# Gated long-convolution block followed by a multi-head top-2 mixture of experts

A Trainium2 kernel in Tile, and a series of changes to it. Each change is traced through the code, then its result is given.

The first phase builds a filter, convolves the normalized context with it through TensorE products against Hankel tiles, and gates the result with a two-layer MLP; a second MLP follows, with a routing job placed among its jobs. The stages of these jobs are Python generators which the loop over `jobs` steps alternately, with `conv` or the weight loads as a side generator. The second phase walks 256 steps of (i, q, e), running every expert on a stack of tokens, weighting it with its gate and summing into `comb`, while `pieces` feeds in the remaining routing, MLP and output work by weight. The products of the MLPs, the routing and the output projection use float32r high and low halves in three terms. Tile inserts all semaphores; pools are opened and closed in stack order on each side of SBUF, so later pools take bytes of closed ones.

## The inputs

The reference program's inputs, by name, type and shape:

~~~text
x: float32 [16, 256, 256]
ctx_1024: float32 [16, 120, 256]
g_xattn: float32 [1]
g_ffn: float32 [1]
L0_xattn_pe: float32 [512, 64]
L0_xattn_W_in: float32 [256, 256]
L0_xattn_b_in: float32 [256]
L0_xattn_g_ln: float32 [256]
L0_xattn_beta_ln: float32 [256]
L0_xattn_Wp1: float32 [64, 320]
L0_xattn_bp1: float32 [320]
L0_xattn_Wp2: float32 [320, 256]
L0_xattn_bp2: float32 [256]
L0_xattn_a: float32 [1]
L0_xattn_g1: float32 [256]
L0_xattn_be1: float32 [256]
L0_xattn_W1a: float32 [256, 512]
L0_xattn_b1a: float32 [512]
L0_xattn_W1b: float32 [512, 256]
L0_xattn_b1b: float32 [256]
L0_xattn_g2: float32 [256]
L0_xattn_be2: float32 [256]
L0_xattn_W2a: float32 [256, 512]
L0_xattn_b2a: float32 [512]
L0_xattn_W2b: float32 [512, 256]
L0_xattn_b2b: float32 [256]
L0_ffn_Wm: float32 [256, 256]
L0_ffn_bm: float32 [256]
L0_ffn_expert_emb: float32 [32, 16]
L0_ffn_W1: float32 [16, 32, 128]
L0_ffn_b1: float32 [16, 128]
L0_ffn_W2: float32 [16, 128, 32]
L0_ffn_b2: float32 [16, 32]
L0_ffn_Wo: float32 [256, 256]
L0_ffn_bo: float32 [256]
~~~

## The kernel

This version passes the check below.

~~~python
from contextlib import ExitStack
from functools import partial
from itertools import chain
import concourse.bass as bass
import concourse.tile as tile
from concourse import mybir
from concourse.masks import make_identity
from concourse._compat import with_exitstack
FP = mybir.dt.float32
FR = mybir.dt.float32r
I32 = mybir.dt.int32
AF = mybir.ActivationFunctionType
ALU = mybir.AluOpType
AX = mybir.AxisListType
PSUM = bass.MemoryType.PSUM
DRAM = bass.MemoryType.DRAM
P = 128
B, L, D = 16, 256, 256
S = 120
SH = S // 2
LF = 512
DPOS = 64
DP1 = DPOS + D
DFF = 2 * D
NM = DFF // P
H, HD, E, I = 8, 32, 16, 128
NT = B * L // P
NB = 8
TB = 512
EPS = 1e-5
PW = 320
CH = 8
NK = D // CH
KST = 3 * HD + 2
GE = 2
AHEAD = 3
LOG2E = 1.4426950408889634
MAGIC = 1.5 * 2**23 + 127
EXP2 = (-0.00132646, 0.00967162, -0.05550735, 0.2402224, -0.69314698)
NH = 4
N1 = 4
BY_SCALAR = 8, 0, 0
FINISH = 8 * 3 * D
ROUTE = 8 * P + 12 * TB + 7 * TB + 4 * P
MLP = 8 * P + 24 * TB + 12 * NM * D
IDLE = 2 * TB
SPARSE = 4
LAG = 2
LOAD = E + 2
LASTS = 28, 18
COLS, at = {}, 0
for name, n in (
    ("bp1", 3), ("bp2", 2), ("g1", 2), ("be1", 2), ("b1a", 4), ("g2", 2), ("be2", 2), ("b2a", 4),
    ("bm", 2), ("b2", 16), ("a", 1), ("g_xattn", 1), ("g_ffn", 1),
):
    COLS[name] = at
    at += n
NCOL = at
ROWS_Z = {n: i * D for i, n in enumerate(("b_in", "g_ln", "beta_ln"))}
ROWS = {n: i * D for i, n in enumerate(("b1b", "b2b", "bo"))}
NROW = 3 * D
@with_exitstack
def block_kernel(
    ctx: ExitStack, tc, x, ctx_t, pe_t, cols, rows_z, rows, W_in, Wp1, Wp2, W1a, W1b, W2a, W2b,
    Wm, emb, W1, b1, W2, Wo, out,
):
    nc = tc.nc
    dram = ctx.enter_context(tc.tile_pool(name="dram", bufs=1, space=DRAM))
    base = ctx.enter_context(tc.tile_pool(name="base", bufs=1))
    const = ctx.enter_context(tc.tile_pool(name="const", bufs=1))
    small = ctx.enter_context(tc.tile_pool(name="small", bufs=2))
    x_tiles = x.rearrange("(t p) d -> p t d", p=P)
    out_tiles = out.rearrange("(t p) d -> p t d", p=P)
    cv = const.tile([P, NCOL], FP, name="cv")
    ident = const.tile([P, P], FP, name="ident")
    rev = const.tile([P, E], FP, name="rev")
    Y = const.tile([P, NT, D], FP, name="Y")
    mv1 = const.tile([P, NT, 2], FP, name="mv1")
    mv2 = const.tile([P, NT, 2], FP, name="mv2")
    mv3 = const.tile([P, NT, 2], FP, name="mv3")
    def col(name, i=0, n=P):
        c = COLS[name] + i
        return cv[0:n, c : c + 1]
    def scalar(name, func):
        t = const.tile([P, 1], FP, name=f"s_{name}")
        nc.scalar.activation(t, col(name), func)
        return t
    def split(hi, lo, src, scale, eng=None):
        eng = eng or nc.vector
        eng.tensor_scalar(hi, src, scale, None, ALU.mult)
        nc.vector.scalar_tensor_tensor(lo, src, scale, hi.bitcast(FP), ALU.mult, ALU.subtract)
    def rsqrt_eps(name, v, n, parts=P, twice=False):
        m = 2 * n if twice else n
        ve, r, t = (
            small.tile([P, m], FP, name=f"{name}_{k}", tag=f"{name}_{k}")[0:parts]
            for k in ("ve", "r", "t")
        )
        nc.vector.tensor_scalar(ve[:, 0:n], v, EPS, None, ALU.add)
        if twice:
            nc.vector.tensor_scalar(ve[:, n:], v, 1 + EPS, EPS * EPS, ALU.mult, ALU.add)
        nc.vector.tensor_scalar(
            t.bitcast(I32), ve.bitcast(I32), 1, None, ALU.arith_shift_right
        )
        nc.vector.tensor_scalar(
            r.bitcast(I32), t.bitcast(I32), -1.0, float(0x5F3759DF), ALU.mult, ALU.add
        )
        for _ in range(3):
            nc.vector.scalar_tensor_tensor(t, r, -0.5, r, ALU.mult, ALU.mult)
            nc.vector.tensor_tensor(t, t, ve, ALU.mult)
            nc.vector.scalar_tensor_tensor(r, t, 1.5, r, ALU.add, ALU.mult)
        return r
    def stats(mv, i, src, parts=P):
        st = small.tile([P, 6], FP, name="bn", tag="bn", bufs=4)[0:parts]
        nc.vector.bn_stats(st, src)
        nc.vector.bn_aggr(mv[0:parts, i, :], st)
    def normed(dst, src, mv, t0, r, by_scalar):
        mean = mv[:, t0 : t0 + 4, 0]
        if by_scalar:
            off = small.tile([P, 4], FP, name="off", tag="off", bufs=4)
            nc.vector.scalar_tensor_tensor(off, mean, -1.0, r, ALU.mult, ALU.mult)
        for j in range(4):
            c = slice(j, j + 1)
            if by_scalar:
                nc.scalar.activation(
                    dst[:, j, :], src[:, j, :], AF.Identity, bias=off[:, c], scale=r[:, c]
                )
            else:
                nc.vector.tensor_scalar(
                    dst[:, j, :], src[:, j, :], mean[:, c], r[:, c], ALU.subtract, ALU.mult
                )
    def three(out, pairs):
        n = len(pairs)
        for i, ((l_hi, l_lo), (r_hi, r_lo)) in enumerate(pairs):
            for j, (l, r) in enumerate(((l_hi, r_hi), (l_hi, r_lo), (l_lo, r_hi))):
                nc.tensor.matmul(
                    out=out, lhsT=l, rhs=r, start=(i == 0 and j == 0),
                    stop=(i == n - 1 and j == 2),
                )
    def shift_through(ps, w, be, b, dst):
        for m in range(NM):
            for k in range(2):
                nc.tensor.matmul(
                    out=ps[:, m : m + 1], lhsT=w[:, k, bass.ts(m, P)], rhs=col(be, k),
                    start=(k == 0), stop=(k == 1),
                )
            yield
        c = COLS[b]
        nc.vector.tensor_tensor(dst, ps[:, 0:NM], cv[:, c : c + NM], ALU.add)
    def pair(pool, name, shape, bufs=1):
        return tuple(
            pool.tile(shape, FR, name=f"{name}_{k}", tag=f"{name}_{k}", bufs=bufs)
            for k in ("hi", "lo")
        )
    def turn(job, bank):
        job.nt = pair(base, "nt", [P, 2, TB])
        for k in range(2):
            ps = bank("turn")
            for j in range(4):
                nc.tensor.transpose(ps[:, bass.ts(j, P)], job.n[:, j, bass.ts(k, P)], ident)
            hi, lo = (t[:, k] for t in job.nt)
            nc.scalar.copy(hi, ps)
            nc.vector.tensor_tensor(lo, ps, hi.bitcast(FP), ALU.subtract)
            yield 4 * P
    def project(ps, job, w, m):
        hi, lo = job.nt
        c = bass.ts(m, P)
        three(ps, [((w[0][:, k, c], w[1][:, k, c]), (hi[:, k], lo[:, k])) for k in range(2)])
    def first(job, bank, w, b, bh, by_table):
        job.s = []
        for m in range(NM):
            ps = bank("first")
            project(ps, job, w, m)
            hi, lo = pair(s_in[0], "s", [P, TB], s_in[1])
            job.s.append((hi, lo))
            f = base.tile([P, TB], FP, name="silu", tag="silu", bufs=2)
            if by_table:
                nc.scalar.activation(hi, ps, AF.Silu, bias=b[:, m : m + 1])
                nc.scalar.activation(f, ps, AF.Silu, bias=b[:, m : m + 1])
            else:
                nc.scalar.activation(f, ps, AF.Tanh, bias=bh[:, m : m + 1], scale=0.5)
                nc.vector.tensor_scalar(f, f, 0.5, 0.5, ALU.mult, ALU.add)
                nc.vector.scalar_tensor_tensor(f, ps, b[:, m : m + 1], f, ALU.add, ALU.mult)
                nc.vector.tensor_copy(hi, f)
            eng = nc.vector if by_table and m >= NM // 2 else nc.gpsimd
            eng.tensor_tensor(lo, f, hi.bitcast(FP), ALU.subtract)
            yield 6 * TB
    def second(job, bank, v, done, wide):
        s = job.s
        def part(ps, j2, j, k, halves, whole):
            c = bass.ts(2 * j2 + j, P)
            for i, (l, r) in halves:
                nc.tensor.matmul(
                    out=ps[:, j, :], lhsT=s[k][l][:, c], rhs=v[r][:, k],
                    start=(k == 0 and i == 0 and not (whole and j)),
                    stop=(k == NM - 1 and i == 2 and not (whole and not j)),
                )
        halves = tuple(enumerate(((0, 0), (0, 1), (1, 0))))
        def two():
            return bank("second").rearrange("p (j d) -> p j d", j=2)
        if wide:
            both = [two(), two()]
            for k in range(NM):
                for h in (halves[:2], halves[2:]):
                    for j in range(4):
                        part(both[j // 2], j // 2, j % 2, k, h, True)
                if k < NM - 1:
                    yield
            for j2 in range(2):
                done(j2, both[j2])
            yield
            return
        for j2 in range(2):
            ps = two()
            for j in range(2):
                for k in range(NM):
                    part(ps, j2, j, k, halves, False)
                if j == 0:
                    yield 3 * NM * D
            done(j2, ps)
            yield 3 * NM * D
    class Mlp2:
        def __init__(self, i):
            self.i = i
        def norms(self):
            t0 = 4 * self.i
            for j in range(4):
                stats(mv2, t0 + j, Y[:, t0 + j, :])
            self.r = rsqrt_eps("r2", mv2[:, t0 : t0 + 4, 1], 4)
        def prep(self):
            t0 = 4 * self.i
            self.x = base.tile([P, 4, D], FP, name="xr", tag="xr")
            nc.sync.dma_start(self.x, x_tiles[:, t0 : t0 + 4, :])
            self.n = base.tile([P, 4, D], FP, name="n", tag="n")
            normed(self.n, Y[:, t0 : t0 + 4, :], mv2, t0, self.r, self.i < BY_SCALAR[1])
            nc.vector.scalar_tensor_tensor(
                self.x, Y[:, t0 : t0 + 4, :], tgx, self.x, ALU.mult, ALU.add
            )
            nc.gpsimd.tensor_tensor(
                self.x, self.x, tb2b.unsqueeze(1).to_broadcast([P, 4, D]), ALU.add
            )
        def first(self, bank):
            return first(self, bank, w2, b2f, b2h, self.i < 2)
        def second(self, bank):
            t0 = 4 * self.i
            def done(j2, ps):
                y = Y[:, t0 + 2 * j2 : t0 + 2 * j2 + 2, :]
                nc.vector.scalar_tensor_tensor(
                    y, ps, tgx, self.x[:, 2 * j2 : 2 * j2 + 2, :], ALU.mult, ALU.add
                )
                for j in (t0 + 2 * j2, t0 + 2 * j2 + 1):
                    stats(mv3, j, Y[:, j, :])
            return second(self, bank, v2, done, self.i < 2)
    def exp(d, y, m, p):
        nc.vector.tensor_scalar(y, d, LOG2E, -126.0, ALU.mult, ALU.max)
        nc.vector.tensor_scalar(m, y, MAGIC, None, ALU.add)
        nc.vector.scalar_tensor_tensor(y, m, MAGIC, y, ALU.subtract, ALU.subtract)
        nc.vector.tensor_scalar(m.bitcast(I32), m.bitcast(I32), 23, None, ALU.logical_shift_left)
        nc.vector.tensor_scalar(p, y, EXP2[0], EXP2[1], ALU.mult, ALU.add)
        nc.vector.tensor_tensor(p, p, y, ALU.mult)
        for c in EXP2[2:]:
            nc.vector.scalar_tensor_tensor(p, p, c, y, ALU.add, ALU.mult)
        nc.vector.scalar_tensor_tensor(y, p, 1.0, m, ALU.add, ALU.mult)
    NG = 4 * H
    grp = [P, NG, E]
    g_d = {}
    class Route:
        def __init__(self, i):
            self.i = i
        def norms(self):
            t0 = 4 * self.i
            self.r = rsqrt_eps("r3", mv3[:, t0 : t0 + 4, 1], 4)
        def prep(self):
            t0 = 4 * self.i
            y = Y[:, t0 : t0 + 4, :]
            self.n = base.tile([P, 4, D], FP, name="n", tag="n")
            normed(self.n, y, mv3, t0, self.r, self.i < BY_SCALAR[2])
            nc.gpsimd.tensor_tensor(y, y, tbo.unsqueeze(1).to_broadcast([P, 4, D]), ALU.add)
        def first(self, bank):
            self.t = pair(route, "t", [P, 2, TB])
            self.td = dram.tile([2, 2, HD, 4, TB], FP, name="t_d", tag="t_d", bufs=2)
            for q in range(2):
                hi, lo = (t[:, q] for t in self.t)
                ps = bank("first")
                project(ps, self, wm, q)
                nc.scalar.activation(hi, ps, AF.Identity, bias=col("bm", q))
                nc.vector.scalar_tensor_tensor(
                    lo, ps, col("bm", q), hi.bitcast(FP), ALU.add, ALU.subtract
                )
                for k, t in enumerate((hi, lo)):
                    nc.sync.dma_start(
                        self.td[q, k].rearrange("r h t -> h r t"), t.bitcast(FP)
                    )
                yield 6 * TB
        def second(self, bank):
            ps = bank("second")
            pairs = [((bd[0][:, q], bd[1][:, q]), tuple(t[:, q] for t in self.t)) for q in range(2)]
            three(ps, pairs)
            lgt = route.tile([P, TB], FP, name="gt", tag="gt")
            nc.scalar.copy(lgt, ps)
            lg = bank("turn")
            for j in range(4):
                nc.tensor.transpose(lg[:, bass.ts(j, P)], lgt[:, bass.ts(j, P)], ident)
            lg = lg.rearrange("p (j q n) -> p j q n", j=4, q=2)
            lg = lg.rearrange("p j q (g e) -> p (j q g) e", e=E)
            def t3(name):
                return route.tile(grp, FP, name=name, tag=name)
            def t2(name):
                return small.tile([P, NG], FP, name=name, tag=name)
            def wide(t):
                return t.unsqueeze(2).to_broadcast(grp)
            top = t2("top")
            nc.vector.tensor_reduce(top, lg, AX.X, ALU.max)
            d = t3("d")
            nc.vector.tensor_tensor(d, lg, wide(top), ALU.subtract)
            yield 7 * TB
            c, one = t3("c"), t3("one")
            ex = t3("ex")
            if self.i:
                exp(d, ex, c, one)
                yield
            else:
                nc.scalar.activation(ex, d, AF.Exp)
            revb = rev.unsqueeze(1).to_broadcast(grp)
            nc.vector.scalar_tensor_tensor(c, d, 0.0, revb, ALU.is_equal, ALU.mult)
            k1 = t2("k1")
            nc.vector.tensor_reduce(k1, c, AX.X, ALU.max)
            nc.vector.tensor_tensor(one, c, wide(k1), ALU.is_equal)
            yield
            nc.vector.scalar_tensor_tensor(d, one, -3e38, d, ALU.mult, ALU.add)
            nc.vector.tensor_reduce(top, d, AX.X, ALU.max)
            nc.vector.tensor_tensor(c, d, wide(top), ALU.is_equal)
            yield
            nc.vector.tensor_tensor(c, c, revb, ALU.mult)
            nc.vector.tensor_reduce(k1, c, AX.X, ALU.max)
            yield
            total = t2("total")
            nc.vector.tensor_reduce(total, ex, AX.X, ALU.add)
            rden = t2("rden")
            nc.vector.reciprocal(rden, total)
            nc.vector.tensor_tensor(d, c, wide(k1), ALU.is_equal)
            nc.gpsimd.tensor_tensor(one, one, d, ALU.add)
            nc.gpsimd.tensor_tensor(ex, ex, one, ALU.mult)
            nc.gpsimd.tensor_tensor(ex, ex, wide(rden), ALU.mult)
            self.ex = ex
            yield
            yield
        def last(self, bank):
            ex = self.ex
            ps = bank("turn")
            for j in range(4):
                nc.tensor.transpose(
                    ps[:, bass.ts(j, P)],
                    ex[:, 8 * j : 8 * j + 8, :].rearrange("p h e -> p (h e)"), ident,
                )
            gt = route.tile([P, TB], FP, name="gt", tag="gt")
            nc.vector.tensor_copy(gt, ps)
            gd = dram.tile([P, TB], FP, name="g_d", tag="g_d", bufs=2)
            nc.sync.dma_start(gd, gt)
            g_d[self.i] = gd
            yield 4 * P
    def some(gen, n=1):
        for _ in range(n):
            next(gen, None)
    def load_stacks(i, td):
        for q in range(2):
            t = stacks[(2 * i + q) % 3]
            for part, n in ((0, 2), (2 * HD, 1)):
                src = bass.AP(
                    tensor=td.tensor, offset=td.offset + 2 * q * HD * 4 * TB,
                    ap=[[4 * TB, n * HD], [1, 4 * TB]],
                )
                nc.sync.dma_start(
                    t[part : part + n * HD].rearrange("p h t -> p (h t)").bitcast(FP), src
                )
    with ExitStack() as ph:
        banks = {
            name: ph.enter_context(tc.tile_pool(name=f"b_{name}", bufs=2, space=PSUM))
            for name in ("turn", "first", "second", "conv")
        }
        def bank(name):
            return banks[name].tile([P, TB], FP, name=f"b_{name}", tag=f"b_{name}")
        early = ph.enter_context(tc.tile_pool(name="early", bufs=2, side="right"))
        s_in = early, NM + 2
        cst = ph.enter_context(ExitStack())
        conv_p = cst.enter_context(tc.tile_pool(name="conv_p", bufs=1, side="right"))
        front_st = ph.enter_context(ExitStack())
        front = front_st.enter_context(tc.tile_pool(name="front", bufs=1))
        zn = conv_p.tile([S, (D + 1) * B], FP, name="zn")
        w1 = tuple(early.tile([P, 2, DFF], FR, name=f"w1_{k}", bufs=1) for k in ("hi", "lo"))
        v1 = tuple(early.tile([P, NM, D], FR, name=f"v1_{k}", bufs=1) for k in ("hi", "lo"))
        filt_d = dram.tile([D, 2 * PW], FP, name="filt_d")
        xs, hankel = {}, {}
        bc = early.tile([P, NROW], FP, name="bc", bufs=1)
        def row(name):
            return bc[:, ROWS[name] : ROWS[name] + D]
        def load_x(i):
            xs[i] = early.tile([P, 4, D], FP, name="xb", tag="xb", bufs=3)
            queue = nc.gpsimd if 2 <= i <= N1 else nc.sync
            queue.dma_start(xs[i], x_tiles[:, 4 * i : 4 * i + 4, :])
        def hank_tile():
            return conv_p.tile([P, CH * L], FP, name="hk", tag="hk", bufs=NH)
        def load_hankel(n):
            t = hank_tile()[0:S].rearrange("p (c l) -> p c l", c=CH)
            for par in range(2):
                src = bass.AP(
                    tensor=filt_d.tensor,
                    offset=filt_d.offset + n * CH * 2 * PW + par * PW,
                    ap=[[1, SH], [2 * PW, CH], [1, L]],
                )
                nc.sync.dma_start(t[par * SH : (par + 1) * SH], src)
            hankel[n] = t
        def staged(src, k, n, queue):
            t = early.tile([P, 4 * D], FP, name="stage", tag="stage", bufs=2)
            t = t.rearrange("p (k n) -> p k n", n=n)[:, 0:k]
            queue.dma_start(t, src)
            return t
        f1, f2, f3 = hank_tile(), hank_tile(), hank_tile()
        s1 = f1[:, 0 : 3 * LF].rearrange("p (m l) -> p m l", m=3)
        window = f1[:, 3 * LF :]
        pe_sb = f2[0:DPOS, 0:LF]
        wp1 = f2[0:DPOS, LF : LF + DP1]
        wp2 = f2[:, LF + DP1 : LF + DP1 + 3 * D].rearrange("p (m d) -> p m d", m=3)
        nc.sync.dma_start(cv, cols)
        nc.sync.dma_start(pe_sb, pe_t)
        nc.sync.dma_start(wp1, Wp1)
        nc.sync.dma_start(wp2[:, 0:2, :], Wp2[0 : 2 * P, :].rearrange("(c p) n -> p c n", p=P))
        nc.sync.dma_start(wp2[0:DPOS, 2, :], Wp2[2 * P : DP1, :])
        w_in = front.tile([P, 2, D], FP, name="w_in")
        nc.scalar.dma_start(w_in, W_in.rearrange("(c p) n -> p c n", p=P))
        ctx_r = ctx_t.rearrange("(c p) n -> p c n", p=P)
        ctx_sb = [
            f3[:, 8 * S * g : 8 * S * (g + 1)].rearrange("p (c n) -> p c n", c=2)
            for g in range(2)
        ]
        ctx_sb += [front.tile([P, 2, 4 * S], FP, name=f"ctx_sb{g}") for g in (2, 3)]
        def load_ctx(g):
            nc.scalar.dma_start(ctx_sb[g], ctx_r[:, :, bass.ts(g, 4 * S)])
        load_ctx(0)
        bz = front.tile([P, 3 * D], FP, name="bz")
        nc.scalar.dma_start(bz, rows_z.partition_broadcast(P))
        load_x(0)
        for g in (1, 2, 3):
            load_ctx(g)
        w1a = staged(W1a.rearrange("(c p) n -> p c n", p=P), 2, DFF, nc.sync)
        nc.scalar.dma_start(bc, rows.partition_broadcast(P))
        w1b = staged(W1b.rearrange("(c p) n -> p c n", p=P), NM, D, nc.sync)
        load_x(1)
        for t, step, start in ((window, 1, 0), (rev, -1, E)):
            nc.gpsimd.iota(
                t, pattern=[[step, t.shape[1]]], base=start, channel_multiplier=0,
                allow_small_or_imprecise_dtypes=True,
            )
        make_identity(nc, ident)
        ones = front.tile([P, 8 * TB // P], FR, name="ones")
        nc.gpsimd.memset(ones.bitcast(FP), 1.0)
        nc.scalar.copy(ones, ones.bitcast(FP))
        unit = dram.tile([P, 8 * TB // P], FP, name="unit")
        nc.scalar.dma_start(unit, ones.bitcast(FP))
        pick = front.tile([S, S], FP, name="pick")
        nc.gpsimd.memset(pick, 0.0)
        nc.gpsimd.memset(pick[0:1], 1.0)
        nc.gpsimd.memset(zn[:, D * B :], 0.0)
        filt = front.tile([P, 2, 2, PW], FP, name="filt")
        nc.gpsimd.memset(filt, 0.0)
        ea = scalar("a", AF.Exp)
        tgx = scalar("g_xattn", AF.Tanh)
        tgf = scalar("g_ffn", AF.Tanh)
        nea = const.tile([P, 1], FP, name="nea")
        nc.vector.tensor_scalar(nea, ea, -1.0, None, ALU.mult)
        nc.scalar.activation(window, window, AF.Exp, scale=nea)
        for m, n in enumerate((P, P, DPOS)):
            ps = bank("first")
            nc.tensor.matmul(
                out=ps[0:n], lhsT=wp1[:, m * P : m * P + n], rhs=pe_sb, start=True, stop=True
            )
            nc.scalar.activation(s1[0:n, m, :], ps[0:n], AF.Silu, bias=col("bp1", m, n))
        for c in range(2):
            ps = bank("first")
            for m, n in enumerate((P, P, DPOS)):
                nc.tensor.matmul(
                    out=ps, lhsT=wp2[0:n, m, bass.ts(c, P)], rhs=s1[0:n, m, :],
                    start=(m == 0), stop=(m == 2),
                )
            for par in range(2):
                nc.vector.scalar_tensor_tensor(
                    filt[:, c, par, SH - 1 + par : SH - 1 + par + LF // 2],
                    ps.rearrange("p (m r) -> p r m", r=2)[:, par, :],
                    col("bp2", c),
                    window.rearrange("p (m r) -> p r m", r=2)[:, par, :],
                    ALU.add, ALU.mult,
                )
            nc.sync.dma_start(
                filt_d[bass.ts(c, P), :], filt[:, c].rearrange("p r w -> p (r w)")
            )
        for n in range(NH):
            load_hankel(n)
        zn3 = zn[:, 0 : D * B].rearrange("s (d b) -> s b d", b=B)
        four = [S, 4, D]
        def zrow(name):
            o = ROWS_Z[name]
            return bz[0:S, o : o + D].unsqueeze(1)
        def context(g, between):
            z = front.tile([S, 4, D], FP, name="z", tag="z", bufs=2)
            mvz = small.tile([P, 4, 2], FP, name="mvz", tag="mvz")
            pz = []
            for j2 in range(2):
                ps = bank("conv" if j2 else "second").rearrange("p (j d) -> p j d", j=2)
                pz.append(ps)
                for j in range(2):
                    for k in range(2):
                        nc.tensor.matmul(
                            out=ps[0:S, j, :], lhsT=ctx_sb[g][:, k, bass.ts(2 * j2 + j, S)],
                            rhs=w_in[:, k, :], start=(k == 0), stop=False,
                        )
                    nc.tensor.matmul(
                        out=ps[0:S, j, :], lhsT=pick, rhs=bz[0:S, 0:D], start=False, stop=True
                    )
                    stats(mvz, 2 * j2 + j, ps[0:S, j, :], S)
                if between is not None:
                    some(between)
            rz = rsqrt_eps("rz", mvz[0:S, :, 1], 4, S)
            off = small.tile([P, 4], FP, name="offz", tag="offz")[0:S]
            nc.vector.scalar_tensor_tensor(off, mvz[0:S, :, 0], -1.0, rz, ALU.mult, ALU.mult)
            for j in range(4):
                nc.scalar.activation(
                    z[:, j, :], pz[j // 2][0:S, j % 2, :], AF.Identity, bias=off[:, j : j + 1],
                    scale=rz[:, j : j + 1],
                )
            eng = nc.gpsimd if g % 2 == 0 else nc.vector
            eng.tensor_tensor(z, z, zrow("g_ln").to_broadcast(four), ALU.mult)
            eng.tensor_tensor(
                zn3[:, 4 * g : 4 * g + 4, :], z, zrow("beta_ln").to_broadcast(four), ALU.add
            )
        done_k = 0
        done_b = 0
        class Mlp1:
            def __init__(self, i):
                self.i = i
            def norms(self):
                i = self.i
                if i + 1 < NB and i + 1 not in xs:
                    load_x(i + 1)
                self.x = xb = xs.pop(i)
                t0 = 4 * i
                for j in range(4):
                    stats(mv1, t0 + j, xb[:, j, :])
                var = mv1[:, t0 : t0 + 4, 1]
                self.r = rsqrt_eps("r1", var, 4, twice=True)
            def prep(self):
                i, t0, xb, both = self.i, 4 * self.i, self.x, self.r
                self.n = early.tile([P, 4, D], FP, name="n1", tag="n1")
                normed(self.n, xb, mv1, t0, both[:, 4:8], i >= BY_SCALAR[0])
                normed(xb, xb, mv1, t0, both[:, 0:4], True)
                nc.gpsimd.tensor_tensor(
                    xb, xb, row("b1b").unsqueeze(1).to_broadcast([P, 4, D]), ALU.add
                )
            def first(self, bank):
                return first(self, bank, w1, b1f, None, True)
            def second(self, bank):
                def done(j2, ps):
                    nonlocal done_b
                    xb = self.x[:, 2 * j2 : 2 * j2 + 2, :]
                    t = 4 * self.i + 2 * j2
                    y = Y[:, t : t + 2, :]
                    d = done_k * CH
                    if d:
                        nc.vector.tensor_tensor(
                            xb[:, :, 0:d], ps[:, :, 0:d], xb[:, :, 0:d], ALU.add
                        )
                        nc.gpsimd.tensor_tensor(
                            y[:, :, 0:d], xb[:, :, 0:d], y[:, :, 0:d], ALU.mult
                        )
                    if d < D:
                        nc.vector.tensor_tensor(y[:, :, d:], ps[:, :, d:], xb[:, :, d:], ALU.add)
                    done_b += 1
                return second(self, bank, v1, done, True)
        y4 = Y.rearrange("p (b h) d -> p h b d", h=2)
        turned = {}
        def conv_mm(k):
            hk = hankel.pop(k)
            ps = bank("conv").rearrange("p (g l) -> p g l", g=2)
            for g in range(2):
                for c in range(4):
                    d = k * CH + 4 * g + c
                    nc.tensor.matmul(
                        out=ps[bass.ts(c, 2 * B), g, :], lhsT=zn[:, d * B : (d + 2) * B],
                        rhs=hk[:, 4 * g + c, :], start=True, stop=True,
                    )
            t = conv_p.tile([P, 2, L], FP, name="cvs", tag="cvs", bufs=2)
            nc.scalar.copy(t, ps)
            turned[k] = t
            if k + NH < NK:
                load_hankel(k + NH)
        def conv_turn(k):
            nonlocal done_k
            t = turned.pop(k)
            ps = bank("turn")
            for h in range(2):
                for g in range(2):
                    nc.tensor.transpose(
                        ps[:, bass.ts(2 * h + g, P)], t[:, g, bass.ts(h, P)], ident
                    )
            v = ps.rearrange("p (h d b) -> p h b d", h=2, d=CH)
            b = done_b
            for h in range(2):
                y = y4[:, h, :, bass.ts(k, CH)]
                if b:
                    nc.vector.tensor_tensor(y[:, 0:b], v[:, h, 0:b], y[:, 0:b], ALU.mult)
                if b < B:
                    nc.vector.tensor_copy(y[:, b:], v[:, h, b:B])
            done_k += 1
        def conv():
            for k in range(NK):
                conv_mm(k)
                if k:
                    conv_turn(k - 1)
                yield
            conv_turn(NK - 1)
            yield
        b1f, b2f, b2h = (const.tile([P, NM], FP, name=n) for n in ("b1f", "b2f", "b2h"))
        def folded(t, g, be, b, w, f):
            for _ in shift_through(bank("first"), t, be, b, f):
                yield
            for k in range(2):
                split(w[0][:, k], w[1][:, k], t[:, k], col(g, k))
        m0 = Mlp1(0)
        fold = folded(w1a, "g1", "be1", "b1a", w1, b1f)
        context(0, None)
        m0.norms()
        m0.prep()
        context(1, fold)
        context(2, fold)
        some(fold)
        for _ in turn(m0, bank):
            pass
        context(3, None)
        nc.scalar.copy(v1[0], w1b)
        nc.gpsimd.tensor_tensor(v1[1], w1b, v1[0].bitcast(FP), ALU.subtract)
        for _ in m0.first(bank):
            pass
        tb2b = const.tile([P, D], FP, name="tb2b")
        nc.vector.tensor_scalar(tb2b, row("b2b"), tgx, None, ALU.mult)
        tbo = const.tile([P, D], FP, name="tbo")
        nc.vector.tensor_scalar(tbo, row("bo"), tgf, None, ALU.mult)
        front_st.close()
        late = ctx.enter_context(tc.tile_pool(name="late", bufs=1))
        w2 = pair(late, "w2", [P, 2, DFF])
        v2 = pair(late, "v2", [P, NM, D])
        def halves(parts, src):
            nc.scalar.copy(parts[0], src)
            nc.gpsimd.tensor_tensor(parts[1], src, parts[0].bitcast(FP), ALU.subtract)
        def early_weights():
            t = staged(W2a.rearrange("(c p) n -> p c n", p=P), 2, DFF, nc.gpsimd)
            yield from folded(t, "g2", "be2", "b2a", w2, b2f)
            nc.vector.tensor_scalar(b2h, b2f, 0.5, None, ALU.mult)
            yield
            t = staged(W2b.rearrange("(c p) n -> p c n", p=P), NM, D, nc.gpsimd)
            halves(v2, t)
            yield
        def late_weights():
            for t in stacks:
                nc.sync.dma_start(
                    t[3 * HD : KST].rearrange("p h t -> p (h t)").bitcast(FP),
                    unit.rearrange("(r p) c -> r (p c)", r=2),
                )
            t = staged(Wm.rearrange("(c p) n -> p c n", p=P), 2, D, nc.sync)
            halves(wm, t)
            t = early.tile([P, 4 * D], FP, name="stage", tag="stage", bufs=2)
            t = t.rearrange("p (q c) -> p q c", c=P)[:, 0:2]
            nc.gpsimd.memset(t, 0.0)
            for q in range(2):
                for g in range(4):
                    nc.sync.dma_start(t[bass.ts(g, HD), q, bass.ts(4 * q + g, E)], emb)
            halves(bd, t)
            yield
            for q in range(2):
                ee = slice(8 * q, 8 * q + 8)
                t = early.tile([P, 4 * D], FP, name="stage", tag="stage", bufs=2)
                t = t.rearrange("p (e i) -> p e i", i=I)[0:KST]
                for g in range(3):
                    nc.sync.dma_start(t[bass.ts(g, HD)], W1[ee].rearrange("e h i -> h e i"))
                for k in range(2):
                    nc.sync.dma_start(
                        t[3 * HD + k : 3 * HD + k + 1], b1[ee].unsqueeze(0)
                    )
                w = wst[0:KST, ee]
                nc.scalar.copy(w, t)
                low = slice(2 * HD, KST)
                nc.gpsimd.tensor_tensor(w[low], t[low], w[low].bitcast(FP), ALU.subtract)
                top = slice(3 * HD, 3 * HD + 1)
                nc.scalar.copy(w[top], t[top])
                yield
            t = staged(Wo.rearrange("(c p) n -> p c n", p=P), 2, D, nc.sync)
            halves(wo, t)
            nc.sync.dma_start(w2s, W2.rearrange("e i o -> i e o"))
            yield
        jobs = [m0] + [Mlp1(i) for i in range(1, NB)]
        for n, job in ((N1 + 1, Mlp2(0)), (N1 + 4, Route(0)), (N1 + 5, Mlp2(1))):
            jobs.insert(n, job)
        route0 = jobs[N1 + 4]
        side, weights = conv(), early_weights()
        since, every = 0, 1
        def mixed(gen, n=9):
            nonlocal since
            for _ in range(n):
                if next(gen, gen) is gen:
                    break
                since += 1
                if since % every == 0:
                    some(side)
                some(weights)
        jobs[1].norms()
        jobs[1].prep()
        for n, job in enumerate(jobs):
            nxt = jobs[n + 1 : n + 3]
            soon = nxt[1] if len(nxt) > 1 else None
            here = isinstance(soon, Mlp1) or (isinstance(soon, Mlp2) and n >= N1)
            if here:
                soon.norms()
            ahead = nxt[0].first(bank) if nxt else iter(())
            rest = job.second(bank)
            mixed(rest, 1)
            if nxt:
                mixed(turn(nxt[0], bank))
            for gen in (rest, ahead, rest, ahead):
                mixed(gen, 1)
            mixed(rest)
            if n == N1 - 1:
                some(side, NK + 1)
                cst.close()
                late2 = ctx.enter_context(tc.tile_pool(name="late2", bufs=1))
                route = ctx.enter_context(tc.tile_pool(name="route", bufs=1))
                wm = pair(late2, "wm", [P, 2, D])
                bd = pair(late2, "bd", [P, 2, P])
                wst = late2.tile([P, E, I], FR, name="wst")
                wo = pair(late2, "wo", [P, 2, D])
                w2s = late2.tile([I, E, HD], FP, name="w2s")
                stacks = [late2.tile([P, 4, TB], FR, name=f"stack{k}") for k in range(3)]
                side, every = late_weights(), SPARSE
            if soon:
                if not here:
                    soon.norms()
                soon.prep()
            mixed(ahead)
            if n == N1 + 3:
                load_stacks(0, route0.td)
            if n == N1 + 5:
                mixed(route0.last(bank))
        some(side, 9)
    with ExitStack() as ph:
        sums = ph.enter_context(ExitStack())
        def open_banks(**bufs):
            return {
                name: sums.enter_context(tc.tile_pool(name=name, bufs=n, space=PSUM))
                for name, n in bufs.items()
            }
        pools = open_banks(hps=2, eo=2, aux=2)
        exps = ph.enter_context(tc.tile_pool(name="exps", bufs=1, side="right"))
        s_in = exps, NM
        combs, gates = {}, {}
        def bank(name):
            pool = pools.get("aux", pools["eo"])
            return pool.tile([P, TB], FP, name="aux", tag="eo" if pool is pools["eo"] else "aux")
        def load_gates(n):
            per = 2 * E // GE
            i, q, e = n // per, n % per // (E // GE), n % (E // GE) * GE
            t = exps.tile([P, GE, TB], FP, name="gates", tag="gates", bufs=4)
            src = bass.AP(
                tensor=g_d[i].tensor, offset=g_d[i].offset + (4 * q * E + e) * TB,
                ap=[[E * TB, 4], [0, HD], [1, GE * TB]],
            )
            nc.sync.dma_start(t.rearrange("p e t -> p (e t)"), src)
            gates[n] = t
        last = None
        def in_order(first, *others):
            nonlocal last
            with ExitStack() as st:
                if last is not None:
                    st.enter_context(tc.issue_after(last.ins))
                last = first()
            with tc.high_priority():
                for f in others:
                    with tc.issue_after(last.ins):
                        last = f()
        def hidden(i, q, e, g2):
            st = stacks[(2 * i + q) % 3]
            ps = pools["hps"].tile([I, 2, TB], FP, name="hps", tag="hps")
            def product(g):
                return nc.tensor.matmul(
                    out=ps[:, g, :], lhsT=wst[0:KST, e, :], rhs=st[0:KST, 2 * g2 + g, :],
                    start=True, stop=True,
                )
            in_order(*(partial(product, g) for g in range(2)))
            t = exps.tile([I, 2, TB], FP, name="hid", tag="hid", bufs=6)
            nc.scalar.activation(t, ps, AF.Gelu)
            return t
        def combine(n, i, q, e, hid):
            gs = gates[n // GE][:, e % GE, :]
            if e % GE == GE - 1:
                gates.pop(n // GE)
            eo = pools["eo"].tile([P, TB], FP, name="eo", tag="eo")
            def product(g):
                return nc.tensor.matmul(
                    out=eo[bass.ts(g, HD)], lhsT=w2s[:, e, :], rhs=hid[g // 2][:, g % 2, :],
                    start=True, stop=True,
                )
            in_order(*(partial(product, g) for g in range(4)))
            if e == 0:
                combs[i, q] = exps.tile([P, TB], FP, name="comb", tag="comb", bufs=2)
            comb = combs[i, q]
            to = comb if e == 0 else exps.tile([P, TB], FP, name="part", tag="part", bufs=2)
            nc.vector.scalar_tensor_tensor(to, eo, col("b2", e), gs, ALU.add, ALU.mult)
            if e:
                nc.gpsimd.tensor_tensor(comb, comb, to, ALU.add)
            if e == E - 1:
                high, low = combs[i, q] = pair(exps, "split", [P, TB], 2)
                nc.vector.tensor_copy(high, comb)
                eng = nc.gpsimd if i + 1 < NB else nc.vector
                eng.tensor_tensor(low, comb, high.bitcast(FP), ALU.subtract)
        def finish(i):
            comb = [combs.pop((i, q)) for q in range(2)]
            for j2 in range(2):
                t0 = 4 * i + 2 * j2
                ps = bank("second").rearrange("p (j d) -> p j d", j=2)
                for j in range(2):
                    c = bass.ts(2 * j2 + j, P)
                    three(ps[:, j, :], [
                        (tuple(t[:, c] for t in comb[q]), (wo[0][:, q], wo[1][:, q]))
                        for q in range(2)
                    ])
                yy = Y[:, t0 : t0 + 2, :]
                nc.vector.scalar_tensor_tensor(yy, ps, tgf, yy, ALU.mult, ALU.add)
                nc.sync.dma_start(out_tiles[:, t0 : t0 + 2, :], yy)
                yield FINISH // 2
        def pieces(i):
            if i:
                yield from finish(i - 1)
            beside = iter(())
            if i + 1 < NB:
                job = routes[i + 1] = Route(i + 1)
                job.norms()
                job.prep()
                yield from turn(job, bank)
                yield from job.first(bank)
                gates_of = job.second(bank)
                yield next(gates_of)
                beside = chain(gates_of, job.last(bank))
            if i + 2 < NB:
                job = Mlp2(i + 2)
                job.norms()
                job.prep()
                for w in chain(turn(job, bank), job.first(bank), job.second(bank)):
                    yield w + (next(beside, None) or 0)
            for w in beside:
                yield w or IDLE
        routes = {0: route0}
        per = 2 * E
        steps = [(i, q, e) for i in range(NB) for q in range(2) for e in range(E)]
        for n in range(AHEAD):
            load_gates(n)
        hids = {n: [hidden(*steps[n], g2) for g2 in range(2)] for n in range(LAG)}
        for n, step in enumerate(steps):
            i, s = n // per, n % per
            if n == (NB - 2) * per + LASTS[-1]:
                sums.close()
                pools = open_banks(hps=3, eo=2)
            if s == 0:
                todo, used = pieces(i), 0
                whole = FINISH * (i > 0)
                if i + 1 < NB:
                    whole += ROUTE + (MLP if i + 2 < NB else 4 * IDLE)
            more = n + LAG < len(steps)
            if more:
                hids[n + LAG] = [hidden(*steps[n + LAG], 0)]
            while used * LASTS[i >= NB - 2] < whole * (s + 1):
                w = next(todo, None)
                if w is None:
                    break
                used += w
            if s == LOAD and i + 1 < NB:
                load_stacks(i + 1, routes[i + 1].td)
            combine(n, *step, hids.pop(n))
            if more:
                hids[n + LAG].append(hidden(*steps[n + LAG], 1))
            if n % GE == GE - 1 and n // GE + AHEAD < len(steps) // GE:
                load_gates(n // GE + AHEAD)
        some(finish(NB - 1), 3)
def kernel(**inputs):
    import numpy as np
    import concourse.bacc as bacc
    from concourse.bass_utils import run_bass_kernel_spmd
    given = {k: np.asarray(v) for k, v in inputs.items()}
    xa = {k[len("L0_xattn_") :]: v for k, v in given.items() if k.startswith("L0_xattn_")}
    ff = {k[len("L0_ffn_") :]: v for k, v in given.items() if k.startswith("L0_ffn_")}
    cols = np.zeros((P, NCOL), np.float32)
    def put(name, v):
        v = v.reshape(-1, v.shape[-1]) if v.ndim > 1 else v.reshape(-1, min(P, v.shape[0]))
        cols[: v.shape[1], COLS[name] : COLS[name] + v.shape[0]] = v.T
    put("bp1", xa["bp1"][: 2 * P])
    cols[: DP1 - 2 * P, COLS["bp1"] + 2] = xa["bp1"][2 * P :]
    for name in ("bp2", "g1", "be1", "b1a", "g2", "be2", "b2a"):
        put(name, xa[name])
    put("bm", ff["bm"])
    put("b2", np.tile(ff["b2"], (1, P // HD)))
    rows_z = np.concatenate([xa[k] for k in ("b_in", "g_ln", "beta_ln")])
    rows = np.concatenate([xa["b1b"], xa["b2b"], ff["bo"]])
    for name, v in (("a", xa["a"]), ("g_xattn", given["g_xattn"]), ("g_ffn", given["g_ffn"])):
        cols[:, COLS[name]] = v
    order = [2 * (SH - 1 - p) + par for par in range(2) for p in range(SH)]
    args = {
        "x": given["x"].reshape(B * L, D),
        "ctx_t": given["ctx_1024"][:, order, :].transpose(2, 0, 1).reshape(D, B * S),
        "pe_t": xa["pe"].T,
        "cols": cols,
        "rows_z": rows_z,
        "rows": rows,
        **{k: xa[k] for k in ("W_in", "Wp1", "Wp2", "W1a", "W1b", "W2a", "W2b")},
        "Wm": ff["Wm"],
        "emb": ff["expert_emb"],
        "W1": ff["W1"],
        "b1": ff["b1"],
        "W2": ff["W2"],
        "Wo": ff["Wo"],
    }
    nc = bacc.Bacc("TRN2", target_bir_lowering=False, num_devices=1)
    arrays, aps = {}, []
    for name, a in args.items():
        a = np.ascontiguousarray(a)
        arrays[f"in_{name}"] = a
        aps.append(
            nc.dram_tensor(
                f"in_{name}", a.shape, mybir.dt.from_np(a.dtype), kind="ExternalInput"
            ).ap()
        )
    aps.append(nc.dram_tensor("out_0", (B * L, D), FP, kind="ExternalOutput").ap())
    with tile.TileContext(nc, schedule_with_timeline_sim=True) as tc:
        block_kernel(tc, *aps)
    r = run_bass_kernel_spmd(nc, [arrays], core_ids=[0])
    return r.results[0]["out_0"].reshape(B, L, D)
~~~

## The check

Each version is built for the chip and then run in the instruction-level simulator with its race detector on. The run must end, and the outputs must be finite and agree with the reference within bounds. A version can fail by a data race (a PSUM bank conflict among them), a semaphore race, a deadlock, NaN or inf, wrong values, a read of memory that it has not written, or a refusal by the build. The simulator fills memory that was never written with NaN and refuses most reads of bytes that still belong to an earlier tile. Tile gives a tile its slot at its first write; tiles of one tag take their slots in the order in which the code first writes them, while other ready work may be reordered; a deadlock over slots is found when the kernel is built.

## Change 1, to the kernel above

~~~diff
--- before.py
+++ after.py
@@ -44,7 +44,6 @@
 ROUTE = 8 * P + 12 * TB + 7 * TB + 4 * P
 MLP = 8 * P + 24 * TB + 12 * NM * D
 IDLE = 2 * TB
-SPARSE = 4
 LAG = 2
 LOAD = E + 2
 LASTS = 28, 18
@@ -699,15 +698,11 @@
             jobs.insert(n, job)
         route0 = jobs[N1 + 4]
         side, weights = conv(), early_weights()
-        since, every = 0, 1
         def mixed(gen, n=9):
-            nonlocal since
             for _ in range(n):
                 if next(gen, gen) is gen:
                     break
-                since += 1
-                if since % every == 0:
-                    some(side)
+                some(side)
                 some(weights)
         jobs[1].norms()
         jobs[1].prep()
@@ -736,7 +731,7 @@
                 wo = pair(late2, "wo", [P, 2, D])
                 w2s = late2.tile([I, E, HD], FP, name="w2s")
                 stacks = [late2.tile([P, 4, TB], FR, name=f"stack{k}") for k in range(3)]
-                side, every = late_weights(), SPARSE
+                side = late_weights()
             if soon:
                 if not here:
                     soon.norms()
~~~

The change drops `SPARSE` and the `since`/`every` counter, so that `mixed` advances `side`, and with it `late_weights`, on every step instead of every fourth. Two things are to be checked: whether the two `stage` slots are released in the order in which `late_weights` first writes its tiles, and whether `wm`, `bd`, `wst` and `stacks` are written only after earlier holders of their bytes are finished.

`late_weights` takes five `stage` tiles: `Wm`, `bd`, `W1` twice, `Wo`. Each is loaded or cleared, and all its readers follow before the next tile of the tag: `halves`, or for `W1` the two `nc.scalar.copy` calls and the `nc.gpsimd.tensor_tensor`. Those readers write single tiles and need no later `stage` tile. The earlier holders `W2a` and `W2b` belong to `early_weights`, which has six yields, and job 0 alone gives ten `mixed` steps. Each third tile therefore waits only on readers earlier in the code, whatever the stepping rate.

`late2` and `route` lie on bytes of the closed `front` and `conv_p`. `front_st.close()` follows all four `context` calls. `conv` has 32 yields in its loop and one after `conv_turn(NK - 1)`, and `some(side, NK + 1)` asks 33 times before `cst.close()`. Every reader of `zn`, `hk` and `cvs` is thus traced before `side = late_weights()`, and the new writes wait on them. The four steps of `late_weights` end in job 4, while `wm` is first read in job 7 and `bd` in job 8.

Verdict: it passes the check.

Result: the version passed the check.

## Change 2, to the kernel above

~~~diff
--- before.py
+++ after.py
@@ -317,7 +317,6 @@
             ex = t3("ex")
             if self.i:
                 exp(d, ex, c, one)
-                yield
             else:
                 nc.scalar.activation(ex, d, AF.Exp)
             revb = rev.unsqueeze(1).to_broadcast(grp)
@@ -325,11 +324,10 @@
             k1 = t2("k1")
             nc.vector.tensor_reduce(k1, c, AX.X, ALU.max)
             nc.vector.tensor_tensor(one, c, wide(k1), ALU.is_equal)
-            yield
             nc.vector.scalar_tensor_tensor(d, one, -3e38, d, ALU.mult, ALU.add)
+            yield
             nc.vector.tensor_reduce(top, d, AX.X, ALU.max)
             nc.vector.tensor_tensor(c, d, wide(top), ALU.is_equal)
-            yield
             nc.vector.tensor_tensor(c, c, revb, ALU.mult)
             nc.vector.tensor_reduce(k1, c, AX.X, ALU.max)
             yield
@@ -357,7 +355,7 @@
             gd = dram.tile([P, TB], FP, name="g_d", tag="g_d", bufs=2)
             nc.sync.dma_start(gd, gt)
             g_d[self.i] = gd
-            yield 4 * P
+            yield
     def some(gen, n=1):
         for _ in range(n):
             next(gen, None)
~~~

The change removes or moves several yields in `Route.second` and makes `Route.last` yield no weight. Two things are to be checked: whether every consumer of these generators, `pieces` and the `used` loop included, accepts a yield of `None` without ending early, and whether `g_d[i + 1]` is set before `load_gates` first asks for it.

`mixed` stops on `next(gen, gen) is gen`, so a `None` counts as a step. The pacing loop does stop on `w is None`, but it reads `pieces`. That passes on the numbers of `finish`, `turn` and `first` and the `7 * TB` of `yield next(gates_of)`; the later bare yields arrive through `beside`, where `or 0` and `w or IDLE` make numbers of them. `Mlp2.second` is not `wide` there, since its index is at least 2. No `None` leaves `pieces` before its end.

After its first yield `second` has four more, so the fifth `next(beside, None)` runs `last` and sets `g_d`. The `Mlp2` chain has 2 + 4 + 4 = 10 items, one `next` each. For i = 1 to 5 the fifth is asked for once 24064 · 28 < 43008 · (s + 1), at s = 15; for i = 0 at s = 13. For i = 6, 20992 · 18 < 21504 · (s + 1) gives s = 17. `load_gates` first asks for `i + 1` at s = 27, where 13 + `AHEAD` = 16. `g_d[0]` is set in job 9, before any gate load.

Verdict: it passes the check.

Result: the version passed the check.

## Change 3, on top of change 1

~~~diff
--- before.py
+++ after.py
@@ -44,6 +44,7 @@
 ROUTE = 8 * P + 12 * TB + 7 * TB + 4 * P
 MLP = 8 * P + 24 * TB + 12 * NM * D
 IDLE = 2 * TB
+SPARSE = 4
 LAG = 2
 LOAD = E + 2
 LASTS = 28, 18
@@ -316,7 +317,6 @@
             ex = t3("ex")
             if self.i:
                 exp(d, ex, c, one)
-                yield
             else:
                 nc.scalar.activation(ex, d, AF.Exp)
             revb = rev.unsqueeze(1).to_broadcast(grp)
@@ -324,11 +324,10 @@
             k1 = t2("k1")
             nc.vector.tensor_reduce(k1, c, AX.X, ALU.max)
             nc.vector.tensor_tensor(one, c, wide(k1), ALU.is_equal)
-            yield
             nc.vector.scalar_tensor_tensor(d, one, -3e38, d, ALU.mult, ALU.add)
+            yield
             nc.vector.tensor_reduce(top, d, AX.X, ALU.max)
             nc.vector.tensor_tensor(c, d, wide(top), ALU.is_equal)
-            yield
             nc.vector.tensor_tensor(c, c, revb, ALU.mult)
             nc.vector.tensor_reduce(k1, c, AX.X, ALU.max)
             yield
@@ -698,7 +697,9 @@
             jobs.insert(n, job)
         route0 = jobs[N1 + 4]
         side, weights = conv(), early_weights()
+        since, every = 0, 1
         def mixed(gen, n=9):
+            nonlocal since
             for _ in range(n):
                 if next(gen, gen) is gen:
                     break
@@ -801,9 +802,10 @@
                 )
             in_order(*(partial(product, g) for g in range(4)))
             if e == 0:
-                combs[i, q] = exps.tile([P, TB], FP, name="comb", tag="comb", bufs=2)
-            comb = combs[i, q]
-            to = comb if e == 0 else exps.tile([P, TB], FP, name="part", tag="part", bufs=2)
+                combs[i, q] = exps.tile([P, TB], FR, name="comb", tag="comb", bufs=3)
+            low = combs[i, q]
+            comb = low.bitcast(FP)
+            to = comb if e == 0 else exps.tile([P, TB], FP, name="part", tag="part", bufs=3)
             nc.vector.scalar_tensor_tensor(to, eo, col("b2", e), gs, ALU.add, ALU.mult)
             if e:
                 nc.gpsimd.tensor_tensor(comb, comb, to, ALU.add)
~~~

The change regroups the yields in `Route.second`, restores unused pacing names, makes `comb` a float32r tile accumulated through a bitcast, and gives `comb` and `part` three buffers each. Two things are to be checked: whether `exps` with the added buffers fits in SBUF beside the open pools, and whether `finish` receives the `split` pair computed from the complete `comb` after `low` is rebound.

`exps` reserves, for each tag, its buffers times its largest tile. `s_hi` and `s_lo` have `NM` = 4 buffers of 2 KiB each, 16 KiB; `gates` has 4 of 4 KiB, 16; `hid` has 6 of 4 KiB, 24; the `split` pair has 2 × 2 of 2 KiB, 8. `comb` and `part` now have three of 2 KiB each, 12 in place of 8. The sum rises from 72 to 76 KiB.

`early` is closed by then, but `base` (20), `const` (35.7), `small` (2.1), `late` (16), `late2` (44, of which 24 are `stacks`) and `route` (18) stay open: 135.8 KiB. The Trainium skill, page "SBUF — State Buffer", gives about 208 KiB usable, so 72.2 remain, and `exps` does not fit.

The second place holds. `comb = low.bitcast(FP)` is bound before `high, low = combs[i, q] = pair(...)` rebinds `low`; the copy and the subtraction read the full sum through `comb`, and `finish` pops the `split` pair. The added bytes alone make the build refuse `exps`.

Verdict: the build refuses it.

Result: the version was refused by the build.

~~~text
ValueError: Not enough space for pool "exps" with 76 kb per partition, max_allocated=0 in MemoryType.SB. There was 72 kb per partition left
  Pool allocated at kernel.py:754
  line 934, in kernel: block_kernel(tc, *aps)
~~~

## Change 4, to the kernel above

~~~diff
--- before.py
+++ after.py
@@ -806,14 +806,16 @@
                 )
             in_order(*(partial(product, g) for g in range(4)))
             if e == 0:
-                combs[i, q] = exps.tile([P, TB], FP, name="comb", tag="comb", bufs=2)
-            comb = combs[i, q]
-            to = comb if e == 0 else exps.tile([P, TB], FP, name="part", tag="part", bufs=2)
+                low = exps.tile([P, TB], FR, name="comb", tag="comb", bufs=4)
+                high = exps.tile([P, TB], FR, name="comb_hi", tag="comb_hi", bufs=2)
+                combs[i, q] = high, low
+            high, low = combs[i, q]
+            comb = low.bitcast(FP)
+            to = comb if e == 0 else exps.tile([P, TB], FP, name="part", tag="part", bufs=3)
             nc.vector.scalar_tensor_tensor(to, eo, col("b2", e), gs, ALU.add, ALU.mult)
             if e:
                 nc.gpsimd.tensor_tensor(comb, comb, to, ALU.add)
             if e == E - 1:
-                high, low = combs[i, q] = pair(exps, "split", [P, TB], 2)
                 nc.vector.tensor_copy(high, comb)
                 eng = nc.gpsimd if i + 1 < NB else nc.vector
                 eng.tensor_tensor(low, comb, high.bitcast(FP), ALU.subtract)
~~~

The change accumulates in a float32r `comb` tile through an FP bitcast, turns it in place into the low half, and replaces `split` by `comb_hi`, with new buffer counts. Two things are to be checked: whether each `comb` and `comb_hi` slot stays held until `finish` has read it, and whether `low`, written first as FP, is a valid float32r operand for the matmuls in `three`.

`comb` has four slots and two tiles per `i`; `finish(i - 1)` opens `pieces(i)`, whose halves of 3072 are both asked for no later than s = 9. The fifth tile, `(i + 1, 0)`, is first written at the following s = 0. `comb_hi` has two slots and is first written at `e == E - 1`, so at s = 15 the readers of `(i - 1, 0)` are already earlier in the code. Both hold their data.

`low` is last written by `eng.tensor_tensor(low, comb, high.bitcast(FP), ALU.subtract)`, element by element in place, through the FR tile. `stacks` are FR tiles filled through `.bitcast(FP)` and multiplied in `hidden` as well, but only DMAs write them that way, so they do not settle it for `low`. Whether `low` is valid after its earlier writes through the FP view `comb` is left open here.

The bytes decide. `exps` needs 16 KiB for the `s` pair, 16 for `gates`, 24 for `hid`, 8 for four `comb`, 4 for two `comb_hi` and 6 for three `part`: 74 KiB, where `split` with two `comb` and two `part` made 72. `base`, `const`, `small`, `late`, `late2` and `route` hold 20 + 35.7 + 2.1 + 16 + 44 + 18 = 135.8 of about 208 usable KiB. Only 72.2 remain, so `exps` cannot be placed.

Verdict: the build refuses it.

Result: the version was refused by the build.

~~~text
ValueError: Not enough space for pool "exps" with 74 kb per partition, max_allocated=0 in MemoryType.SB. There was 72 kb per partition left
  Pool allocated at kernel.py:758
  line 939, in kernel: block_kernel(tc, *aps)
~~~
